# A change to a kernel

A Trainium2 kernel in raw Bass. Each change is traced through the code before it is run; then its result is given, and at the end why.

## The inputs

From the reference program:

~~~python
kernel_name = 'mk_xattn_ffn_d2_seqx_r8_9a1ffc'
~~~

The reference program's inputs, by name, type and shape:

~~~text
x: float32 [32, 128, 128]
ctx_1024: float32 [32, 128, 128]
mask_BxS2_if1: int32 [32, 128]
mask_Bx1xSxS2_ff0: float32 [32, 1, 128, 128]
L0_xattn_Wq: float32 [128, 128]
L0_xattn_bq: float32 [128]
L0_xattn_Wk: float32 [128, 128]
L0_xattn_bk: float32 [128]
L0_xattn_Wv: float32 [128, 128]
L0_xattn_bv: float32 [128]
L0_xattn_Wo: float32 [128, 128]
L0_xattn_bo: float32 [128]
L0_ffn_Ws1: float32 [128, 64]
L0_ffn_Ws2: float32 [64, 128]
L0_ffn_W1: float32 [8, 128, 64]
L0_ffn_W2: float32 [8, 64, 128]
L0_ffn_Wr: float32 [128, 8]
L1_xattn_wq: float32 [128, 16, 8]
L1_xattn_wk: float32 [128, 16, 8]
L1_xattn_wv: float32 [128, 16, 8]
L1_xattn_wo: float32 [16, 8, 128]
L1_ffn_q_w: float32 [1024, 128]
L1_ffn_k_w: float32 [1024, 128]
L1_ffn_v_w: float32 [64, 128, 128]
L1_ffn_o_w: float32 [64, 128, 128]
L1_ffn_sel_v_w: float32 [64, 128]
L1_ffn_sel_o_w: float32 [64, 128]
L1_ffn_route_scale: float32 [1]
~~~

## The kernel

This version passes the check below.

~~~python
from contextlib import ExitStack
import concourse.bass as bass
from concourse import mybir
F32 = mybir.dt.float32
F32R = mybir.dt.float32r
BF16 = mybir.dt.bfloat16
I32 = mybir.dt.int32
ALU = mybir.AluOpType
ACT = mybir.ActivationFunctionType
AX_X = mybir.AxisListType.X
P = 128
SLOT = 32
RING = 3
TAKEN = -3.0e38
MASKED = -1.0e30
EPS = 1e-5
COST = {"act": (55, 0.84), "dve": (68, 1.04), "pool": (120, 3.4), "sp": (600, 0.0), "pe": (110, 0.0)}
SLOWER = {("dve", "reciprocal"): (68, 6.4), ("pool", "tensor_tensor"): (140, 2.0),
          ("pool", "affine_select"): (127, 0.91)}
POINTER = 70.0
NOTICE = {"pe": 200.0, "act": 190.0, "dve": 180.0, "pool": 110.0, "sp": 1760.0}
OWN_NOTICE = 60.0
WINDOW = 50.0
class Step:
    def __init__(self, engine, fn, args, kw, after, sem, by, cost):
        self.engine, self.fn, self.args, self.kw = engine, fn, args, kw
        self.after, self.sem, self.by, self.cost = after, sem, by, cost
        self.signals = by > 1
        self.count = 0
        self.then = []
        self.rest = cost
        self.start = None
        self.end = None
class Engine:
    def __init__(self, eng):
        self.eng, self.queue = eng, []
    def count(self, totals):
        for s in self.queue:
            if s.signals:
                totals[s.sem.name] = totals.get(s.sem.name, 0) + s.by
                s.count = totals[s.sem.name]
    def emit(self):
        reached = {}
        for s in self.queue:
            waits = {}
            for w in s.after:
                if reached.get(w.sem.name, 0) < w.count:
                    reached[w.sem.name] = w.count
                    waits[w.sem.name] = w
            for w in sorted(waits.values(), key=lambda w: -w.end - seen(w, s)):
                self.eng.wait_ge(w.sem, w.count)
            ins = s.fn(*s.args, **s.kw)
            if s.signals:
                ins.then_inc(s.sem, s.by)
class Stage:
    def __init__(self, sems, made):
        self.sems, self.made = sems, made
        self.lines = {}
    def put(self, engine, fn, *args, after=(), sem=None, by=1, cost=None, **kw):
        for w in after:
            w.signals = True
        if cost is None:
            fixed, each = SLOWER.get((engine, fn.__name__), COST[engine])
            sizes = [a.free_size() for a in (*args, *kw.values()) if isinstance(a, bass.AP)]
            cost = fixed + each * (max(sizes) if each else 0) + POINTER * (engine != "pool" and 1 in sizes)
        s = Step(engine, fn, args, kw, list(after), sem or self.sems[engine], by, cost)
        line = self.lines.setdefault(engine, [])
        for w in {*after, *line[-1:]}:
            w.then.append(s)
        line.append(s)
        self.made.append(s)
        return s
def seen(w, s):
    return OWN_NOTICE if w.engine == s.engine else NOTICE[w.engine]
def merge(stages, made, engines):
    for s in reversed(made):
        s.rest += max((t.rest + (seen(s, t) if s in t.after else 0.0) for t in s.then), default=0.0)
    free = {e: 0.0 for e in engines}
    lines = [line[::-1] for st in stages for line in st.lines.values()]
    while lines:
        ready = []
        for line in lines:
            s = line[-1]
            if s.start is None:
                if any(w.end is None for w in s.after):
                    continue
                s.start = max((w.end + seen(w, s) for w in s.after), default=0.0)
            ready.append((max(free[s.engine], s.start), line))
        soon = min(r[0] for r in ready) + WINDOW
        start, line = max((r for r in ready if r[0] <= soon), key=lambda r: r[1][-1].rest)
        s = line.pop()
        s.end = free[s.engine] = start + s.cost
        engines[s.engine].queue.append(s)
        lines = [x for x in lines if x]
def program(nc, x_in, ctx_in, mask_in, bias_in, Wq0, bq0, Wk0, bk0, Wv0, bv0, Wo0, bo0,
            Ws1, Ws2, W1, W2, Wr, wq1, wk1, wv1, wo1, q_w, k_w, v_w, o_w, selv_w, selo_w, rscale,
            out):
    B, S, D = x_in.shape
    assert S == P and D == P
    NH, HD = wq1.shape[1], wq1.shape[2]
    NJ = P // SLOT
    NT = NH // NJ
    E0, F0 = W1.shape[0], W1.shape[2]
    NPAIR = E0 * F0 // P
    NE = 8
    H1 = v_w.shape[0] // NE
    G1 = H1 * NE
    SCALE0 = float(HD) ** -0.5
    SCALE1 = float(P) ** -0.5
    MROW0 = HD
    MROW1 = 3 * HD
    with ExitStack() as ctx:
        def sb(name, shape, dt=F32):
            return ctx.enter_context(nc.sbuf_tensor(name, shape, dt))
        def sem(name):
            return ctx.enter_context(nc.semaphore(name))
        psA = ctx.enter_context(nc.psum_tensor("psA", [P, 2, 512], F32))
        psB = ctx.enter_context(nc.psum_tensor("psB", [P, 2, 512], F32))
        psC = ctx.enter_context(nc.psum_tensor("psC", [P, 2, 1024], F32))
        ident = sb("ident", [P, P])
        ident_r = sb("ident_r", [P, P], F32R)
        ident_b = sb("ident_b", [P, P], BF16)
        causal = sb("causal", [P, P])
        minus_half = sb("minus_half", [P, 1])
        ones_r = sb("ones_r", [P, P], F32R)
        ones32 = sb("ones32", [P, SLOT])
        earlier = sb("earlier", [P, NE])
        WqS0 = sb("WqS0", [P, NH, SLOT], BF16)
        WkS0 = sb("WkS0", [P, NH, SLOT], BF16)
        Wv0b = sb("Wv0b", [P, P], BF16)
        Wo0b = sb("Wo0b", [P, P], BF16)
        bqS = sb("bqS", [P, NT], BF16)
        bkS = sb("bkS", [P, NT], BF16)
        bvb = sb("bvb", [P, P], BF16)
        bob = sb("bob", [P, P], BF16)
        Ws1s = sb("Ws1s", [P, F0])
        Ws2s = sb("Ws2s", [F0, P])
        W1s = sb("W1s", [P, E0, F0])
        W2s = sb("W2s", [P, NPAIR, P])
        Wrs = sb("Wrs", [P, E0])
        WqS1 = sb("WqS1", [P, NH, SLOT])
        WkS1 = sb("WkS1", [P, NH, SLOT])
        Wv1s = sb("Wv1s", [P, P])
        Wo1s = sb("Wo1s", [P, P])
        one_row = sb("one_row", [P, 1])
        less_q = sb("less_q", [P, 1])
        less_k = sb("less_k", [P, 1])
        selT = sb("selT", [P, 2 * G1])
        rs = sb("rs", [P, 1])
        M = sb("M", [P, H1, P])
        Vh = sb("Vh", [P, G1, P], F32R)
        Vl = sb("Vl", [P, G1, P], BF16)
        Oh = sb("Oh", [P, G1, P], F32R)
        Ol = sb("Ol", [P, G1, P], BF16)
        max_rows = sb("max_rows", [P, 1])
        x_sb = sb("x_sb", [P, 2, P])
        ctx_sb = sb("ctx_sb", [P, 2, P])
        mrow_i = sb("mrow_i", [P, 2, P], I32)
        mcol_i = sb("mcol_i", [P, 2, 1], I32)
        bias_sb = sb("bias_sb", [P, 2, P])
        ctxT = sb("ctxT", [P, 2, P])
        x2 = sb("x2", [P, 2, P])
        x3 = sb("x3", [P, 2, P])
        res = sb("res", [P, P])
        stA = sb("stA", [P, 6])
        mvA = sb("mvA", [P, 2])
        rsA = sb("rsA", [P, 1])
        xnbA = sb("xnbA", [P, P], BF16)
        xTbA = sb("xTbA", [P, P], BF16)
        ctxTb = sb("ctxTb", [P, P], BF16)
        maskq = sb("maskq", [P, P], BF16)
        keyrow = sb("keyrow", [P, P])
        keycol = sb("keycol", [P, 1])
        QKb = sb("QKb", [P, 2, NT, P], BF16)
        Qb, Kb = QKb[:, 0], QKb[:, 1]
        UA = QKb.rearrange("p n t s -> p (n t s)").bitcast(F32)
        bdA = sb("bdA", [P, NT, NJ, P], BF16)
        Qs = sb("Qs", [P, NT, P], BF16)
        Ks = sb("Ks", [P, NT, P], BF16)
        Q2 = sb("Q2", [P, NT, P], BF16)
        Vb = sb("Vb", [P, P], BF16)
        Vb2 = sb("Vb2", [P, P], BF16)
        Vaug = sb("Vaug", [P, NH, HD + 1])
        nmA = sb("nmA", [P, NT, NJ])
        MtA = sb("MtA", [P, NT, NJ, SLOT], BF16)
        PTA = sb("PTA", [P, 2, NT, P])
        rdA = sb("rdA", [P, NH])
        atb = sb("atb", [P, NH, HD], BF16)
        atTb = sb("atTb", [P, P], BF16)
        obA = sb("obA", [P, P], BF16)
        ob2 = sb("ob2", [P, P], BF16)
        x1 = sb("x1", [P, P])
        xnA = sb("xnA", [P, P])
        xTA = sb("xTA", [P, P])
        lg = sb("lg", [P, E0])
        top8 = sb("top8", [P, 8])
        gap = sb("gap", [P, 1])
        egap = sb("egap", [P, 1])
        sure = sb("sure", [P, 1])
        prob = sb("prob", [P, E0])
        hg = PTA[:, 0].rearrange("p t s -> p (t s)").rearrange("p (e f) -> p e f", e=E0)
        hT = PTA[:, 1]
        hs = sb("hs", [F0, P])
        hs2 = sb("hs2", [F0, P])
        stB = sb("stB", [P, 6])
        mvB = sb("mvB", [P, 2])
        rsB = sb("rsB", [P, 1])
        xnB = sb("xnB", [P, P])
        xTB = sb("xTB", [P, P])
        bh = sb("bh", [P, P], F32R)
        bl = sb("bl", [P, P], F32R)
        Qh1 = sb("Qh1", [P, NT, P])
        Qs1 = sb("Qs1", [P, NT, P], F32R)
        Ks1 = sb("Ks1", [P, NT, P], F32R)
        Q21 = sb("Q21", [P, NT, P], F32R)
        Vaug1 = sb("Vaug1", [P, NH, HD + 1])
        nmB = sb("nmB", [P, NT, NJ])
        MtB = sb("MtB", [P, NT, NJ, SLOT], F32R)
        PTB = sb("PTB", [P, 2, NT, P])
        rdB = sb("rdB", [P, NH])
        atB = sb("atB", [P, NH, HD])
        atTB = sb("atTB", [P, P])
        stC = sb("stC", [P, 6])
        mvC = sb("mvC", [P, 2])
        rsC = sb("rsC", [P, 1])
        xnC = sb("xnC", [P, P])
        xTC = sb("xTC", [P, P])
        xTh = sb("xTh", [P, P], F32R)
        xTl = sb("xTl", [P, P], F32R)
        xTb = sb("xTb", [P, P], BF16)
        yh = sb("yh", [P, H1, P], F32R)
        yl = sb("yl", [P, H1, P], F32R)
        nmC = sb("nmC", [P, H1])
        lessmax = sb("lessmax", [P, H1, P], F32R)
        den = sb("den", [P, H1 // NJ, P])
        rdC = sb("rdC", [P, H1])
        with nc.sbuf_tensor("PTC", [P, H1, P], F32) as PTC, nc.sbuf_tensor("v_sb", [P, H1, P], F32) as v_sb:
            pass
        ch = sb("ch", [P, H1, P], F32R)
        cl = sb("cl", [P, H1, P], F32R)
        cb_ = sb("cb", [P, H1, P], BF16)
        gp = sb("gp", [P, 2 * H1, NE])
        gt = sb("gt", [P, 2 * H1, NE])
        first = sb("first", [P, 2 * H1, NE])
        second = sb("second", [P, 2 * H1, NE])
        gp2 = sb("gp2", [P, 2 * H1, NE])
        best2 = sb("best2", [P, 2, 2 * H1])
        m1, m2 = best2[:, 0], best2[:, 1]
        r1 = sb("r1", [P, 2 * H1])
        gsum = sb("gsum", [P, 2 * H1])
        gate = sb("gate", [P, 2 * H1, NE])
        gateO = sb("gateO", [P, H1, NE])
        TE = sb("TE", [P, RING, NE // 2, P])
        DE = TE
        accO = sb("accO", [P, NE // 2, P])
        with nc.sbuf_tensor("raw", [P, 2, 1024], F32) as raw:
            pass
        bdB = sb("bdB", [P, NT, NJ, P], F32R)
        def counters(tag):
            return {e: sem(f"{e}_{tag}") for e in ("pe", "act", "dve", "pool", "sp")}
        semW, semA, semB, semC = (counters(t) for t in ("setup", "A", "B", "C"))
        s_in = [sem(f"in{k}") for k in range(2)]
        s_bias = [sem(f"bias{k}") for k in range(2)]
        s_out = [sem(f"out{k}") for k in range(2)]
        s_weights = [sem(f"weights{k}") for k in range(5)]
        s_raw = [sem(f"raw{k}") for k in range(2)]
        engines = {"pe": Engine(nc.tensor), "act": Engine(nc.scalar), "dve": Engine(nc.vector),
                   "pool": Engine(nc.gpsimd), "sp": Engine(nc.sync)}
        T, V, A, G, SY = nc.tensor, nc.vector, nc.scalar, nc.gpsimd, nc.sync
        def mm(st, o, l, r, start, stop, after=()):
            n = r.free_size()
            if l.free_size() <= SLOT:
                ns = 69.0
            elif l.dtype == F32:
                ns = max(218.0, 4 * n / 2.4)
            else:
                ns = max(107.0 if l.dtype == F32R else 56.0, n / 2.4)
            return st.put("pe", T.matmul, o, l, r, start=start, stop=stop, after=after, cost=ns)
        def over_heads(ap2, n):
            return ap2.unsqueeze(1).to_broadcast([ap2.shape[0], n, ap2.shape[1]])
        def along(ap2, n):
            return ap2.unsqueeze(2).to_broadcast([ap2.shape[0], ap2.shape[1], n])
        def f(ap):
            return ap.bitcast(F32)
        state = {}
        made = []
        W, IN, SA, SB, SC = (Stage(x, made) for x in (semW, semW, semA, semB, semC))
        def load(dst, src, s, after=(), cost=None):
            return W.put("sp", SY.dma_start, dst, src, sem=s, by=16, after=after, cost=cost)
        def wide(v, n=P):
            return v.rearrange("(a n) -> a n", a=1).to_broadcast([n, v.shape[0]])
        zi = W.put("pool", G.memset, ident[:], 0.0)
        zi2 = W.put("pool", G.affine_select, out=ident[:], in_=ident[:], compare_op=ALU.not_equal,
                    fill=1.0, base=0, pattern=[[-1, P]], channel_multiplier=1, after=[zi])
        id_r = W.put("pool", G.tensor_copy, ident_r[:], ident[:], after=[zi2])
        id_b = W.put("pool", G.tensor_copy, ident_b[:], ident[:], after=[zi2])
        zc = W.put("pool", G.memset, causal[:], 0.0)
        cq = W.put("pool", G.affine_select, out=causal[:], in_=causal[:], compare_op=ALU.is_ge,
                   fill=MASKED, base=0, pattern=[[-1, P]], channel_multiplier=1, after=[zc])
        c1 = W.put("pool", G.memset, ones32[:], 1.0)
        ones_done = W.put("act", A.activation, ones_r[:], causal[:], ACT.Identity, bias=1.0, scale=0.0,
                          after=[cq])
        c2 = W.put("pool", G.memset, minus_half[:], -0.5)
        for e in range(NE):
            c3 = W.put("pool", G.memset, earlier[:, e:e + 1], float(NE - e))
        z0 = W.put("pool", G.memset, WqS0[:], 0.0)
        z1 = W.put("pool", G.memset, WkS0[:], 0.0)
        z2 = W.put("pool", G.memset, WqS1[:], 0.0)
        z3 = W.put("pool", G.memset, WkS1[:], 0.0)
        zq = W.put("dve", V.memset, MtA[:], 0.0)
        zr = W.put("dve", V.memset, MtB[:].bitcast(F32), 0.0)
        zbd = W.put("dve", V.memset, bdA[:], 0.0)
        zv = W.put("dve", V.memset, Vaug[:, :, HD:HD + 1], 1.0)
        zv1 = W.put("dve", V.memset, Vaug1[:, :, HD:HD + 1], 1.0)
        rows3 = PTB[0:1, 0].rearrange("p t (j s) -> p t j s", j=NJ)
        w0 = W.put("dve", V.memset, rows3, 0.0)
        wa = W.put("dve", V.memset, rows3[:, 0, :, MROW1:MROW1 + 2], 1.0, after=[w0])
        wb = W.put("dve", V.memset, rows3[:, 1, :, 2 * HD:3 * HD], -1.0, after=[w0])
        wc = W.put("dve", V.memset, rows3[:, 2, :, HD:2 * HD], -1.0, after=[w0])
        wd = W.put("dve", V.memset, rows3[:, 2, :, MROW1:MROW1 + 2], 1.0, after=[w0])
        we = W.put("dve", V.memset, rows3[:, 3, :, MROW0:MROW0 + 2], 1.0, after=[w0])
        bias_rows = PTB[0:NT, 1, 0:2].rearrange("p n (j s) -> p n j s", j=NJ)
        zb = W.put("dve", V.memset, bias_rows, 0.0)
        wq0_raw = raw[:, 0, 0:P]
        wk0_raw = raw[:, 0, P:2 * P]
        wv0_raw = raw[:, 0, 2 * P:3 * P]
        wo0_raw = raw[:, 0, 3 * P:4 * P]
        wq1_raw = raw[:, 0, 4 * P:5 * P]
        wk1_raw = raw[:, 0, 5 * P:6 * P]
        bv_raw = raw[:, 0, 6 * P:7 * P]
        bo_raw = raw[:, 0, 7 * P:8 * P]
        sel_raw = raw[:, 1, 0:P]
        def loads_of(s, pairs, after=()):
            for dst, src in pairs:
                got = load(dst, src, s, after=after)
            return got
        biases_in = loads_of(s_weights[0], (
            (bias_rows[:, n, :, 0:HD], v.rearrange("(t j d) -> t j d", j=NJ, d=HD)) for n, v in enumerate((bq0, bk0))),
            after=[zb])
        attn0_in = loads_of(s_weights[1], (
            (wk0_raw, Wk0), (wq0_raw, Wq0), (wv0_raw, Wv0), (bv_raw, wide(bv0)), (wo0_raw, Wo0), (bo_raw, wide(bo0))))
        attn1_in = loads_of(s_weights[2], (
            (wk1_raw, wk1.rearrange("d n h -> d (n h)")), (wq1_raw, wq1.rearrange("d n h -> d (n h)")),
            (Wv1s[:], wv1.rearrange("d n h -> d (n h)")), (Wo1s[:], wo1.rearrange("n h d -> (n h) d"))))
        ffn0_in = loads_of(s_weights[3], (
            (Wrs[:], Wr), (W1s[:], W1.rearrange("e d f -> d e f")), (Ws1s[:], Ws1), (Ws2s[:], Ws2),
            (W2s[:], W2.rearrange("(a e) f d -> (e f) a d", a=NPAIR))))
        switch_in = loads_of(s_weights[4], (
            (sel_raw[0:G1, :], selv_w), (sel_raw[G1:2 * G1, :], selo_w), (rs[:], wide(rscale))))
        sc = W.put("act", A.activation, WqS0[:, :, 0:HD], wq0_raw.rearrange("p (n d) -> p n d", d=HD),
                   ACT.Copy, after=[attn0_in, z0])
        sc = W.put("act", A.activation, WkS0[:, :, 0:HD], wk0_raw.rearrange("p (n d) -> p n d", d=HD),
                   ACT.Copy, after=[z1])
        sc = W.put("act", A.activation, Wv0b[:], wv0_raw, ACT.Copy)
        sc = W.put("act", A.activation, Wo0b[:], wo0_raw, ACT.Copy)
        sc = W.put("act", A.activation, bvb[:], bv_raw, ACT.Copy)
        scaled0 = W.put("act", A.activation, bob[:], bo_raw, ACT.Copy)
        for r in range(3):
            sc = W.put("act", A.mul, WqS1[:, :, r * HD:(r + 1) * HD],
                       wq1_raw.rearrange("p (n d) -> p n d", d=HD), SCALE0, after=[z2, attn1_in])
            sc = W.put("act", A.activation, WkS1[:, :, r * HD:(r + 1) * HD],
                       wk1_raw.rearrange("p (n d) -> p n d", d=HD), ACT.Copy, after=[z3])
        scaled = sc
        for n in range(4):
            tr = mm(W, psA[:, 0, n:n + 1], rows3[:, n].rearrange("a j s -> a (j s)"), ones32[0:1, 0:1],
                    True, True, after=[wa, wb, wc, wd, we, c1])
        tb = mm(W, psA[:, 0, 8:8 + NT], bias_rows[:, 0].rearrange("t j s -> t (j s)"), ident[0:NT, 0:NT],
                True, True, after=[biases_in, zb, zi2])
        tb = mm(W, psA[:, 0, 16:16 + NT], bias_rows[:, 1].rearrange("t j s -> t (j s)"), ident[0:NT, 0:NT],
                True, True)
        d1 = W.put("dve", V.tensor_copy, one_row[:], psA[:, 0, 0:1], after=[tb])
        d1 = W.put("dve", V.tensor_copy, less_q[:], psA[:, 0, 1:2])
        d1 = W.put("dve", V.tensor_copy, less_k[:], psA[:, 0, 2:3])
        d0 = W.put("dve", V.tensor_copy, max_rows[:], psA[:, 0, 3:4])
        d1 = W.put("dve", V.tensor_copy, bqS[:], psA[:, 0, 8:8 + NT])
        columns_done = W.put("dve", V.tensor_scalar, bkS[:], psA[:, 0, 16:16 + NT], max_rows[:], None, ALU.add,
                   after=[d0])
        ts = W.put("pe", T.transpose, psB[:, 0, 0:P], sel_raw, ident[:], after=[switch_in, zi2])
        small_done = W.put("dve", V.tensor_copy, selT[:], psB[:, 0, 0:P], after=[ts])
        qload = load(raw[:, 0, :].rearrange("p (h d) -> p h d", h=H1),
                     q_w.rearrange("(h p) d -> p h d", p=P), s_raw[0], after=[scaled])
        kload = load(raw[:, 1, :].rearrange("p (h d) -> p h d", h=H1),
                     k_w.rearrange("(h p) d -> p h d", p=P), s_raw[1], after=[ts])
        for h in range(H1):
            mh = mm(W, psC[:, 0, h * P:(h + 1) * P], raw[:, 0, h * P:(h + 1) * P],
                    raw[:, 1, h * P:(h + 1) * P], True, True, after=[qload, kload])
        Mdone = W.put("act", A.activation, M[:].rearrange("p h d -> p (h d)"), psC[:, 0, :], ACT.Copy,
                      after=[mh])
        last_read = [Mdone, Mdone]
        cut_done = {}
        n = 0
        for name, src, hi_sb, lo_sb in (("v", v_w, Vh, Vl), ("o", o_w, Oh, Ol)):
            for h in range(H1):
                k = n % 2
                got = load(raw[:, k, :].rearrange("p (e n) -> p e n", e=NE),
                           src[h * NE:(h + 1) * NE].rearrange("e p n -> p e n"), s_raw[k],
                           after=[last_read[k]], cost=1700.0)
                for e in (h * NE, h * NE + NE // 2):
                    hsl = hi_sb[:, e:e + NE // 2, :].rearrange("p e n -> p (e n)")
                    lsl = lo_sb[:, e:e + NE // 2, :].rearrange("p e n -> p (e n)")
                    part = raw[:, k, (e - h * NE) * P:(e - h * NE + NE // 2) * P]
                    hi = W.put("act", A.activation, hsl, part, ACT.Copy, after=[got])
                    lo = W.put("dve", V.tensor_tensor, lsl, part, f(hsl), ALU.subtract, after=[hi, got])
                last_read[k] = lo
                cut_done[name, h] = lo
                n += 1
        state["bdB_zero"] = W.put("dve", V.memset, bdB[:].bitcast(F32), 0.0, after=last_read)
        def layernorm(st, x, stats, mv, rstd, dst, after):
            a = st.put("dve", V.bn_stats, stats[:], x, after=after)
            a = st.put("dve", V.bn_aggr, mv[:], stats[:], after=[a])
            p = st.put("dve", V.tensor_scalar, rstd[:], mv[:, 1:2], EPS, None, ALU.add, after=[a])
            p = st.put("pool", G.tensor_tensor, rstd[:], rstd[:], minus_half[:], ALU.pow, after=[p, c2])
            return st.put("dve", V.tensor_scalar, dst[:], x, mv[:, 0:1], rstd[:], ALU.subtract, ALU.mult,
                          after=[p])
        def since(*keys):
            return [state[k] for k in keys if k in state]
        def loads(b):
            k = b % 2
            for key, dst, src in (("x1", x_sb[:, k], x_in[b]), ("ctx", ctx_sb[:, k], ctx_in[b]),
                                  ("mask", mrow_i[:, k], wide(mask_in[b])),
                                  ("mask", mcol_i[:, k], mask_in[b].rearrange("(s a) -> s a", a=1))):
                state["in", b] = IN.put("sp", SY.dma_start, dst, src, sem=s_in[k], by=16,
                                        after=since((key, b - 2)))
        def load_bias(b):
            state["inbias", b] = IN.put("sp", SY.dma_start, bias_sb[:, b % 2], bias_in[b, 0],
                                        sem=s_bias[b % 2], by=16, after=since(("bias", b - 2)))
        def slot_blocks(slots, bd):
            for j in range(NJ):
                rows_j = slice(SLOT * j, SLOT * (j + 1))
                yield bd[rows_j, :, j, :], slots[rows_j]
        def attend(st, ps, free, Qslot, Kslot, Qwithmax, bd, kd, Mt, nm, PT, Vp, U, at, rden,
                   mask_q, mask_k, mrow, scale, ident_mm, ready, vready, key_bias=None):
            def scores(t, bank, tiles, pairs, spread_done, after):
                o = ps[:, bank, :].rearrange("p (j s) -> p j s", j=NJ)
                for n, (l, r) in enumerate(pairs):
                    mm(st, o, l, r, n == 0, False, after=after)
                return mm(st, o, tiles[:, t, :], bd[:, t], not pairs, True,
                          after=[spread_done] if pairs else [spread_done, *after])
            for t in range(NT):
                bank = t % 2
                s = scores(t, bank, Qslot, mask_q, kd, [*ready, *free[bank]])
                m = st.put("dve", V.tensor_reduce, nm[:, t, :], ps[:, bank, :].rearrange("p (j s) -> p j s", j=NJ),
                           AX_X, ALU.max, negate=True, after=[s])
                free[bank] = [m]
            hv = Mt[:, :, :, mrow]
            hi = st.put("dve", V.tensor_copy, hv, nm[:], after=[m])
            lo = st.put("dve", V.tensor_tensor, Mt[:, :, :, mrow + 1], nm[:],
                        f(hv) if Mt.dtype == F32R else hv, ALU.subtract, after=[hi])
            for t in range(NT):
                tp = mm(st, ps[:, 0, t * P:(t + 1) * P], Mt[:, t].rearrange("p j s -> p (j s)"), ident_mm,
                        True, True, after=[lo, *free[0]])
            q = f(Qslot[:]) if Qslot.dtype == F32R else Qslot[:]
            q2 = st.put("dve", V.tensor_tensor, Qwithmax[:], ps[:, 0, :].rearrange("p (t s) -> p t s", t=NT),
                        q, ALU.add, after=[tp])
            free[0] = [q2]
            for to, frm in slot_blocks(Qwithmax, bd):
                qd = st.put("dve", V.tensor_copy, to, frm, after=[q2, s],
                            cost=COST["dve"][0] + NT * P * (0.26 if bd.dtype == BF16 else 0.52))
            used = [[], []]
            for t in range(NT):
                s = scores(t, 1, Kslot, mask_k, qd, [*free[1]])
                e = st.put("act", A.activation, PT[:, t % 2].rearrange("p t s -> p (t s)"), ps[:, 1, :],
                           ACT.Exp, scale=scale, after=[s, *used[t % 2]],
                           **({} if key_bias is None else {"bias": key_bias}))
                free[1] = [e]
                if key_bias is not None:
                    e = st.put("pool", G.affine_select, out=PT[:, t % 2], in_=PT[:, t % 2],
                               compare_op=ALU.is_ge, fill=0.0, base=0, pattern=[[0, NJ], [1, P]],
                               channel_multiplier=-1, after=[e])
                for j in range(NJ):
                    pv = mm(st, ps[SLOT * j:SLOT * j + HD + 1, 0, t * P:(t + 1) * P], Vp[:, NJ * t + j, :],
                            PT[:, t % 2, j, :], True, True, after=[e, vready, *free[0]])
                used[t % 2] = [pv]
            u = st.put("act", A.activation, U, ps[:, 0, :], ACT.Copy, after=[pv])
            free[0] = [u]
            for t in range(NT):
                tp = st.put("pe", T.transpose, ps[:, 1, t * P:(t + 1) * P], U[:, t * P:(t + 1) * P], ident[:],
                            after=[u, *free[1]])
            o = ps[:, 1, :].rearrange("p (n w) -> p n w", n=NH)
            r = st.put("dve", V.reciprocal, rden[:], o[:, :, HD], after=[tp])
            a = st.put("dve", V.tensor_tensor, at[:], o[:, :, 0:HD], along(rden[:], HD), ALU.mult, after=[r])
            free[1] = [a]
            return a, s
        freeA = {0: [columns_done], 1: [columns_done]}
        freeB = {0: [small_done], 1: []}
        freeC = [[[Mdone], [Mdone]], [[Mdone], [Mdone]]]
        s_bdA, s_bdB = sem("bdA"), sem("bdB")
        def stage_a(b):
            st = SA
            k = b % 2
            x = x_sb[:, k]
            loaded = state["in", b]
            mk = st.put("pool", G.tensor_scalar, keyrow[:], mrow_i[:, k], 0, MASKED, ALU.is_le, ALU.mult,
                        after=[loaded, cq, *since(("maskused", b - 1))])
            mk1 = st.put("pool", G.tensor_scalar, keycol[:], mcol_i[:, k], 0, MASKED, ALU.is_le, ALU.mult)
            mk2 = st.put("pool", G.tensor_tensor, maskq[:], keyrow[:], causal[:], ALU.add, after=[mk])
            state["mask", b] = mk1
            n = layernorm(st, x, stA, mvA, rsA, xnbA, [loaded])
            tc = st.put("pe", T.transpose, psA[:, 1, 0:P], ctx_sb[:, k], ident[:], after=[loaded, zi2, *freeA[1]])
            state["ctx", b] = tc
            cb = st.put("act", A.activation, ctxTb[:], psA[:, 1, 0:P], ACT.Copy, after=[tc])
            cc = st.put("act", A.activation, ctxT[:, k], psA[:, 1, 0:P], ACT.Copy,
                        after=since(("ctxTused", b - 2)))
            state["ctxT", b] = cc
            wq = WqS0[:].rearrange("p n s -> p (n s)")
            wk = WkS0[:].rearrange("p n s -> p (n s)")
            for t in range(NT):
                kk = mm(st, psA[:, 1, t * P:(t + 1) * P], wk[:, t * P:(t + 1) * P], ctxTb[:], True, True,
                        after=[cc, scaled0])
            kb = st.put("act", A.activation, Kb.rearrange("p t s -> p (t s)"), psA[:, 1, :], ACT.Copy,
                        after=[kk])
            ks = st.put("pool", G.tensor_tensor, Ks[:], Kb, along(bkS[:], P), ALU.add, after=[kb, columns_done])
            for to, frm in slot_blocks(Ks, bdA):
                kd = st.put("sp", SY.dma_start, to, frm, sem=s_bdA, by=16,
                            after=[ks, zbd, *since(("bdA", b - 1))])
            v = mm(st, psA[:, 1, 0:P], ctxTb[:], Wv0b[:], True, True, after=[kb])
            vb = st.put("act", A.activation, Vb[:], psA[:, 1, 0:P], ACT.Copy, after=[v])
            vb2 = st.put("pool", G.tensor_tensor, Vb2[:], Vb[:], bvb[:], ALU.add, after=[vb, scaled0])
            va = st.put("act", A.activation, Vaug[:, :, 0:HD], Vb2[:].rearrange("p (n d) -> p n d", d=HD), ACT.Copy,
                        after=[vb2, zv])
            psb = psA[:, 0, 0:64].bitcast(BF16)
            tp = st.put("pe", T.transpose, psb, xnbA[:], ident_b[:], after=[n, id_b, *freeA[0]])
            c = st.put("act", A.activation, xTbA[:], psb, ACT.Copy, after=[tp])
            for t in range(NT):
                q = mm(st, psA[:, 0, t * P:(t + 1) * P], wq[:, t * P:(t + 1) * P], xTbA[:], True, True, after=[c])
            qb = st.put("act", A.activation, Qb.rearrange("p t s -> p (t s)"), psA[:, 0, :], ACT.Copy,
                        after=[q])
            qs = st.put("pool", G.tensor_tensor, Qs[:], Qb, along(bqS[:], P), ALU.add, after=[qb])
            free = {0: [qb], 1: [vb]}
            a, bd_read = attend(st, psA, free, Qs, Ks, Q2, bdA, kd, MtA, nmA, PTA, Vaug, UA, atb, rdA,
                       [(ident_b[:], over_heads(maskq[:], NT))], [], MROW0, SCALE0, ident_b[:], [qs, mk2, zq], va,
                       keycol[:])
            state["bdA", b] = bd_read
            tp = st.put("pe", T.transpose, psA[:, 1, 0:64].bitcast(BF16), atb[:].rearrange("p n d -> p (n d)"),
                        ident_b[:], after=[a, *free[1]])
            state["maskused", b] = tp
            c = st.put("act", A.activation, atTb[:], psA[:, 1, 0:64].bitcast(BF16), ACT.Copy, after=[tp])
            o = mm(st, psA[:, 0, 0:P], atTb[:], Wo0b[:], True, True, after=[c, *free[0]])
            ob = st.put("act", A.activation, obA[:], psA[:, 0, 0:P], ACT.Copy, after=[o])
            o2 = st.put("dve", V.tensor_tensor, ob2[:], obA[:], bob[:], ALU.add, after=[ob])
            xx = st.put("dve", V.tensor_tensor, x1[:], x, ob2[:], ALU.add, after=[o2])
            state["x1", b] = xx
            n = layernorm(st, x1[:], stA, mvA, rsA, xnA, [xx])
            tp = st.put("pe", T.transpose, psA[:, 1, 0:P], xnA[:], ident[:], after=[n])
            xt = st.put("act", A.activation, xTA[:], psA[:, 1, 0:P], ACT.Copy, after=[tp])
            rl = mm(st, psA[:, 0, 0:E0], xTA[:], Wrs[:], True, True, after=[xt, ffn0_in])
            l = st.put("dve", V.tensor_copy, lg[:], psA[:, 0, 0:E0], after=[rl])
            t8 = st.put("dve", V.max, top8[:], lg[:], after=[l])
            gp_ = st.put("dve", V.tensor_tensor, gap[:], top8[:, 1:2], top8[:, 0:1], ALU.subtract, after=[t8])
            hid = mm(st, psA[:, 1, :], xTA[:], W1s[:].rearrange("p e f -> p (e f)"), True, True)
            sh = mm(st, psA[0:F0, 0, 0:P], Ws1s[:], xTA[:], True, True, after=[l])
            eg = st.put("act", A.activation, egap[:], gap[:], ACT.Exp, after=[gp_])
            r_ = st.put("act", A.activation, hs[:], psA[0:F0, 0, 0:P], ACT.Relu, after=[sh])
            r2_ = st.put("act", A.activation, hs2[:], hs[:], ACT.Square, after=[r_])
            su = st.put("dve", V.tensor_scalar, sure[:], egap[:], 1.0, 1.0, ALU.add, ALU.is_equal, after=[eg])
            pr = st.put("dve", V.tensor_scalar, prob[:], lg[:], top8[:, 0:1], sure[:], ALU.is_equal, ALU.mult,
                        after=[su])
            hgs = st.put("dve", V.scalar_tensor_tensor, hg, psA[:, 1, :].rearrange("p (e f) -> p e f", e=E0),
                         0.0, along(prob[:], F0), ALU.max, ALU.mult, after=[pr, hid])
            hgf = hg.rearrange("p e f -> p (e f)")
            for a_ in range(NPAIR):
                tp = st.put("pe", T.transpose, psA[:, 1, a_ * P:(a_ + 1) * P], hgf[:, a_ * P:(a_ + 1) * P],
                            ident[:], after=[hgs])
            hq = st.put("act", A.activation, hT.rearrange("p a s -> p (a s)"), psA[:, 1, :], ACT.Square,
                        after=[tp])
            mm(st, psA[:, 0, 0:P], hs2[:], Ws2s[:], True, False, after=[r2_])
            for a_ in range(NPAIR):
                y = mm(st, psA[:, 0, 0:P], hT[:, a_, :], W2s[:, a_, :], False, a_ == NPAIR - 1, after=[hq])
            xo = st.put("dve", V.tensor_tensor, x2[:, k], psA[:, 0, 0:P], x1[:], ALU.add,
                        after=[y, *since(("x2used", b - 2))])
            state["x2", b] = xo
            freeA[0], freeA[1] = [xo], [hq]
        def stage_b(b):
            st = SB
            k = b % 2
            x = x2[:, k]
            loaded = state["inbias", b]
            b0 = st.put("act", A.activation, bh[:], bias_sb[:, k], ACT.Copy, after=[loaded, *since(("biasused", b - 1))])
            b1 = st.put("pool", G.tensor_tensor, bl[:], bias_sb[:, k], f(bh[:]), ALU.subtract, after=[b0])
            state["bias", b] = b1
            wq = WqS1[:].rearrange("p n s -> p (n s)")
            wk = WkS1[:].rearrange("p n s -> p (n s)")
            Qh1f = Qh1[:].rearrange("p t s -> p (t s)")
            for t in range(NT):
                kk = mm(st, psB[:, 1, t * P:(t + 1) * P], wk[:, t * P:(t + 1) * P], ctxT[:, k], True, True,
                        after=[scaled, state["ctxT", b], *freeB[1]])
            kh = st.put("act", A.activation, Qh1f.bitcast(F32R), psB[:, 1, :], ACT.Identity, bias=one_row[:],
                        after=[kk, columns_done])
            k2 = st.put("dve", V.scalar_tensor_tensor, Ks1[:].rearrange("p t s -> p (t s)"), Qh1f, less_k[:],
                        psB[:, 1, :], ALU.mult, ALU.add, after=[kh])
            for to, frm in slot_blocks(Ks1, bdB):
                kd = st.put("sp", SY.dma_start, f(to), f(frm), sem=s_bdB, by=16,
                            after=[k2, state["bdB_zero"], *since(("bdB", b - 1))])
            v = mm(st, psB[:, 1, 0:P], ctxT[:, k], Wv1s[:], True, True, after=[k2, attn1_in])
            state["ctxTused", b] = v
            va = st.put("act", A.activation, Vaug1[:, :, 0:HD],
                        psB[:, 1, 0:P].rearrange("p (n d) -> p n d", d=HD), ACT.Copy, after=[v, zv1])
            n = layernorm(st, x, stB, mvB, rsB, xnB, [state["x2", b]])
            tp = st.put("pe", T.transpose, psB[:, 0, 0:P], xnB[:], ident[:], after=[n, zi2, *freeB[0]])
            c = st.put("act", A.activation, xTB[:], psB[:, 0, 0:P], ACT.Copy, after=[tp])
            for t in range(NT):
                q = mm(st, psB[:, 0, t * P:(t + 1) * P], wq[:, t * P:(t + 1) * P], xTB[:], True, True, after=[c])
            qh = st.put("act", A.activation, Qh1f.bitcast(F32R), psB[:, 0, :], ACT.Copy, after=[q, k2])
            q2 = st.put("dve", V.scalar_tensor_tensor, Qs1[:].rearrange("p t s -> p (t s)"), Qh1f, less_q[:],
                        psB[:, 0, :], ALU.mult, ALU.add, after=[qh])
            free = {0: [q2], 1: [va]}
            a, bd_read = attend(st, psB, free, Qs1, Ks1, Q21, bdB, kd, MtB, nmB, PTB, Vaug1, Qh1f, atB, rdB,
                       [(ident_r[:], over_heads(bh[:], NT)), (ident_r[:], over_heads(bl[:], NT))],
                       [(bh[:], over_heads(ident_r[:], NT)), (bl[:], over_heads(ident_r[:], NT))],
                       MROW1, 1.0, ident_r[:], [q2, b1, id_r, zr], va)
            state["bdB", b] = bd_read
            tp = st.put("pe", T.transpose, psB[:, 1, 0:P], atB[:].rearrange("p n d -> p (n d)"), ident[:],
                        after=[a, *free[1]])
            state["biasused", b] = tp
            c = st.put("act", A.activation, atTB[:], psB[:, 1, 0:P], ACT.Copy, after=[tp])
            o = mm(st, psB[:, 0, 0:P], atTB[:], Wo1s[:], True, True, after=[c, *free[0]])
            xo = st.put("dve", V.tensor_tensor, x3[:, k], psB[:, 0, 0:P], x, ALU.add,
                        after=[o, *since(("x3used", b - 2))])
            state["x2used", b] = xo
            state["x3", b] = xo
            freeB[0], freeB[1] = [xo], [c]
        turn = [0]
        parity = [0]
        def pair():
            p = turn[0] % 2
            turn[0] += 1
            return psC[:, p], p
        def experts(lhs, w_hi, w_lo, h, g_of, gates_ready, after):
            st = SC
            i = parity[0] % RING
            parity[0] += 1
            ps, p = pair()
            for half in (1, 0):
                o = ps[:, 512 * half:512 * half + 512]
                e0 = h * NE + half * (NE // 2)
                wh = w_hi[:, e0:e0 + NE // 2].rearrange("p e n -> p (e n)")
                wl = w_lo[:, e0:e0 + NE // 2].rearrange("p e n -> p (e n)")
                mm(st, o, lhs[0], wh, True, False, after=[*after, *freeC[p][half]])
                mm(st, o, lhs[1], wh, False, False)
                z = mm(st, o, lhs[2], wl, False, True)
                if half:
                    z1_ = z
            te = []
            for e in range(NE // 2):
                te.append(st.put("act", A.activation, TE[:, i, e], ps[:, 512 + e * P:512 + (e + 1) * P],
                                 ACT.Copy, scale=g_of(h, e + NE // 2),
                                 after=[z1_, gates_ready, *since(("fe", i))]))
            for e in range(NE // 2):
                de = st.put("dve", V.scalar_tensor_tensor, DE[:, i, e], ps[:, e * P:(e + 1) * P],
                            g_of(h, e), TE[:, i, e], ALU.mult, ALU.add,
                            after=[z, te[e], gates_ready, *since(("fe", i))])
            freeC[p][:] = [de], [te[-1]]
            state["de", i] = de
            return i, de
        def head(b):
            st = SC
            k = b % 2
            x = x3[:, k]
            n = layernorm(st, x, stC, mvC, rsC, xnC, [state["x3", b]])
            yield
            ps, p = pair()
            tp = st.put("pe", T.transpose, ps[:, 0:P], xnC[:], ident[:], after=[n, zi2, *freeC[p][0]])
            h_ = st.put("act", A.activation, xTh[:], ps[:, 0:P], ACT.Copy, after=[tp])
            c = st.put("act", A.activation, xTC[:], ps[:, 0:P], ACT.Copy)
            xb_ = st.put("act", A.activation, xTb[:], ps[:, 0:P], ACT.Copy)
            l_ = st.put("dve", V.tensor_tensor, xTl[:], ps[:, 0:P], f(xTh[:]), ALU.subtract, after=[h_, xb_])
            gl = mm(st, ps[:, 512:512 + 2 * G1], xTC[:], selT[:], True, True,
                    after=[c, small_done, *freeC[p][1]])
            gpf = gp[:].rearrange("p g e -> p (g e)")
            e_ = st.put("act", A.activation, gpf, ps[:, 512:512 + 2 * G1], ACT.Exp, scale=-1.0, after=[gl])
            freeC[p][:] = [l_], [e_]
            g = st.put("dve", V.tensor_scalar, gpf, gpf, -1.0, -1.0, ALU.mult, ALU.add, after=[e_])
            yield
            ps, p = pair()
            for h in range(H1):
                y = mm(st, ps[:, h * P:(h + 1) * P], M[:, h], xTC[:], True, True, after=[c, Mdone, *freeC[p][h // 4]])
                if h % 4 == 3:
                    i = h // 4
                    yhf = yh[:, 4 * i:4 * i + 4].rearrange("p h s -> p (h s)")
                    ylf = yl[:, 4 * i:4 * i + 4].rearrange("p h s -> p (h s)")
                    yy = st.put("act", A.activation, yhf, ps[:, 512 * i:512 * i + 512], ACT.Copy, after=[y])
                    yx = st.put("dve", V.tensor_tensor, ylf, ps[:, 512 * i:512 * i + 512], f(yhf), ALU.subtract,
                                after=[yy])
                    freeC[p][i] = [yx]
            g = st.put("dve", V.tensor_reduce, m1, gp[:], AX_X, ALU.max, after=[g])
            def first_best(src, best, dst, after):
                a = st.put("dve", V.tensor_tensor, gt[:], src[:], along(best, NE), ALU.is_equal, after=after)
                a = st.put("dve", V.tensor_tensor, gt[:], gt[:], over_heads(earlier[:], 2 * H1), ALU.mult,
                           after=[a, c3])
                a = st.put("dve", V.tensor_reduce, r1[:], gt[:], AX_X, ALU.max, after=[a])
                return st.put("dve", V.tensor_tensor, dst[:], gt[:], along(r1[:], NE), ALU.is_equal, after=[a])
            g = first_best(gp, m1, first, [g])
            yield
            ps, p = pair()
            for h in range(H1):
                s = mm(st, ps[:, h * P:(h + 1) * P], yh[:, h], xTh[:], True, True, after=[yy, *freeC[p][h // 4]])
            g = st.put("dve", V.scalar_tensor_tensor, gp2[:].rearrange("p g e -> p (g e)"),
                       first[:].rearrange("p g e -> p (g e)"), TAKEN, gpf, ALU.mult, ALU.add, after=[g])
            g = st.put("dve", V.tensor_reduce, m2, gp2[:], AX_X, ALU.max, after=[g])
            g = first_best(gp2, m2, second, [g])
            dg = []
            for i in range(H1 // 4):
                four = slice(4 * i, 4 * i + 4)
                nm = st.put("dve", V.tensor_reduce, nmC[:, four],
                            ps[:, 512 * i:512 * i + 512].rearrange("p (h s) -> p h s", h=4), AX_X,
                            ALU.max, negate=True, after=[s])
                dg.append(st.put("pool", G.tensor_tensor, lessmax[:, four], over_heads(ident[:], 4),
                                 along(nmC[:, four], P), ALU.mult, after=[nm, *since(("lessmax", b - 1))]))
                freeC[p][i] = [nm]
            both = best2[:].rearrange("p n g -> p (n g)")
            q = st.put("dve", V.reciprocal, both, both, after=[g])
            q = st.put("dve", V.tensor_tensor, gsum[:], m1, m2, ALU.add, after=[q])
            q = st.put("dve", V.tensor_scalar, gsum[:], gsum[:], -1e-9, None, ALU.min, after=[q])
            q = st.put("dve", V.reciprocal, gsum[:], gsum[:], after=[q])
            q = st.put("dve", V.tensor_scalar, gsum[:], gsum[:], rs[:], None, ALU.mult, after=[q, switch_in])
            q1 = st.put("dve", V.tensor_tensor, m1, m1, gsum[:], ALU.mult, after=[q])
            q2 = st.put("dve", V.tensor_tensor, m2, m2, gsum[:], ALU.mult, after=[q])
            q1 = st.put("pool", G.tensor_tensor, first[:], first[:], along(m1, NE), ALU.mult, after=[q2])
            q2 = st.put("pool", G.tensor_tensor, second[:], second[:], along(m2, NE), ALU.mult)
            gt_ = st.put("pool", G.tensor_tensor, gate[:], first[:], second[:], ALU.add, after=[q1, q2])
            yield
            ps, p = pair()
            for i in range(H1 // 4):
                o = ps[:, 512 * i:512 * i + 512]
                yhf = yh[:, 4 * i:4 * i + 4].rearrange("p h s -> p (h s)")
                ylf = yl[:, 4 * i:4 * i + 4].rearrange("p h s -> p (h s)")
                mm(st, o, xTh[:], yhf, True, False, after=[*freeC[p][i]])
                mm(st, o, xTh[:], ylf, False, False, after=[yx])
                mm(st, o, xTl[:], yhf, False, False)
                s = mm(st, o, ones_r[:], lessmax[:, 4 * i:4 * i + 4].rearrange("p h s -> p (h s)"), False, True,
                       after=[dg[i], ones_done])
                ex = st.put("act", A.activation, PTC[:, 4 * i:4 * i + 4].rearrange("p h s -> p (h s)"), o,
                            ACT.Exp, scale=SCALE1, after=[s])
                freeC[p][i] = [ex]
            state["lessmax", b] = ex
            state["C", b] = ex, xb_, gt_
        def values(b):
            st = SC
            ex, xb_, gt_ = state["C", b]
            summed = []
            for h in range(H1):
                i, de = experts((xTh[:], xTl[:], xTb[:]), Vh, Vl, h, lambda h, e: gate[:, h, e:e + 1], gt_,
                                [cut_done["v", h], xb_])
                fe = st.put("pool", G.tensor_tensor, DE[:, i, 0:2], DE[:, i, 0:2], DE[:, i, 2:4], ALU.add, after=[de])
                vv = st.put("pool", G.tensor_tensor, v_sb[:, h], DE[:, i, 0], DE[:, i, 1], ALU.add, after=[fe])
                state["fe", i] = vv
                summed.append(vv)
                yield
                if h == 4:
                    ps, p = pair()
                    for hh in range(H1):
                        j, t = hh % NJ, hh // NJ
                        dn = mm(st, ps[SLOT * j:SLOT * (j + 1), t * P:(t + 1) * P], ones32[:], PTC[:, hh], True, True,
                                after=[ex, c1, *freeC[p][0]])
                    dc = st.put("act", A.activation, den[:].rearrange("p t s -> p (t s)"), ps[:, 0:H1 // NJ * P],
                                ACT.Copy, after=[dn])
                    for t in range(H1 // NJ):
                        dn = st.put("pe", T.transpose, ps[:, 512 + t * P:512 + (t + 1) * P], den[:, t], ident[:],
                                    after=[dc, *freeC[p][1]])
                    rd = st.put("dve", V.reciprocal, rdC[:],
                                ps[:, 512:512 + H1 * SLOT].rearrange("p (h s) -> p h s", s=SLOT)[:, :, 0],
                                after=[dn])
                    go = st.put("dve", V.tensor_tensor, gateO[:], gate[:, H1:2 * H1], along(rdC[:], NE), ALU.mult,
                                after=[rd, gt_])
                    freeC[p][:] = [dc], [rd]
            cut = []
            ps, p = pair()
            for h in range(H1):
                o = mm(st, ps[:, h * P:(h + 1) * P], v_sb[:, h], PTC[:, h], True, True, after=[summed[h], *freeC[p][h // 4]])
                if h % 4 == 3:
                    i = h // 4
                    chf = ch[:, 4 * i:4 * i + 4].rearrange("p h s -> p (h s)")
                    clf = cl[:, 4 * i:4 * i + 4].rearrange("p h s -> p (h s)")
                    cbf = cb_[:, 4 * i:4 * i + 4].rearrange("p h s -> p (h s)")
                    cx = st.put("act", A.activation, chf, ps[:, 512 * i:512 * i + 512], ACT.Copy, after=[o])
                    cz = st.put("act", A.activation, cbf, f(chf), ACT.Copy, after=[cx])
                    cy = st.put("dve", V.tensor_tensor, clf, ps[:, 512 * i:512 * i + 512], f(chf), ALU.subtract,
                                after=[cx])
                    freeC[p][i] = [cy]
                    cut.append([cy, cz])
            state["context", b] = go, cut
        def output(b):
            st = SC
            k = b % 2
            x = x3[:, k]
            go, cut = state["context", b]
            for h in range(H1):
                i, de = experts((ch[:, h], cl[:, h], cb_[:, h]), Oh, Ol, h, lambda h, e: gateO[:, h, e:e + 1], go,
                                [*cut[h // 4], cut_done["o", h]])
                if h:
                    before = accO[:] if h > 1 else DE[:, first_i]
                    fe = st.put("pool", G.tensor_tensor, accO[:], before, DE[:, i], ALU.add,
                                after=[de, *([fe] if h > 1 else since("accOread"))])
                    state["fe", i] = fe
                    if h == 1:
                        state["fe", first_i] = fe
                else:
                    first_i = i
                yield
            fe = st.put("pool", G.tensor_tensor, accO[:, 0:2], accO[:, 0:2], accO[:, 2:4], ALU.add, after=[fe])
            fe = st.put("pool", G.tensor_tensor, accO[:, 0], accO[:, 0], accO[:, 1], ALU.add, after=[fe])
            rr = st.put("pool", G.tensor_tensor, res[:], accO[:, 0], x, ALU.add,
                        after=[fe, *since(("stored", b - 1))])
            state["x3used", b] = state["accOread"] = rr
            state["stored", b] = st.put("sp", SY.dma_start, out[b], res[:], sem=s_out[k], by=16, after=[rr])
        def run(parts, count=None):
            n = 0
            while n != count and next(parts, parts) is not parts:
                n += 1
        def stage_c(b):
            if b == 0:
                nxt = head(0)
                run(nxt)
            body = values(b)
            nxt = head(b + 1) if b + 1 < B else iter(())
            run(body, 6)
            run(nxt, 1)
            run(body)
            tail = output(b)
            for some in (2, 1, 3):
                run(tail, some)
                run(nxt, 1)
            run(tail)
            run(nxt)
        loads(0)
        for i in range(B + 2):
            if i + 1 < B:
                loads(i + 1)
            if i < B:
                load_bias(i)
                stage_a(i)
            if 0 <= i - 1 < B:
                stage_b(i - 1)
            if 0 <= i - 2 < B:
                stage_c(i - 2)
        merge([IN, SC, SA, SB, W], made, engines)
        end = [state["stored", b] for b in range(max(0, B - 2), B)]
        totals = {}
        for e in engines.values():
            e.count(totals)
        block = ctx.enter_context(nc.Block())
        @block.tensor
        def _(eng):
            engines["pe"].emit()
        @block.scalar
        def _(eng):
            engines["act"].emit()
        @block.vector
        def _(eng):
            engines["dve"].emit()
        @block.gpsimd
        def _(eng):
            engines["pool"].emit()
        @block.sync
        def _(eng):
            engines["sp"].emit()
            for s in end:
                eng.wait_ge(s.sem, s.count)
_INS = ["x", "ctx_1024", "mask_BxS2_if1", "mask_Bx1xSxS2_ff0", "L0_xattn_Wq", "L0_xattn_bq", "L0_xattn_Wk",
        "L0_xattn_bk", "L0_xattn_Wv", "L0_xattn_bv", "L0_xattn_Wo", "L0_xattn_bo", "L0_ffn_Ws1", "L0_ffn_Ws2",
        "L0_ffn_W1", "L0_ffn_W2", "L0_ffn_Wr", "L1_xattn_wq", "L1_xattn_wk", "L1_xattn_wv", "L1_xattn_wo",
        "L1_ffn_q_w", "L1_ffn_k_w", "L1_ffn_v_w", "L1_ffn_o_w", "L1_ffn_sel_v_w", "L1_ffn_sel_o_w",
        "L1_ffn_route_scale"]
def kernel(**inputs):
    import numpy as np
    import concourse.bacc as bacc
    from concourse.bass_utils import run_bass_kernel_spmd
    nc = bacc.Bacc("TRN2", target_bir_lowering=False, num_devices=1)
    arrays, args = {}, []
    for name in _INS:
        a = np.ascontiguousarray(inputs[name])
        arrays[f"in_{name}"] = a
        args.append(nc.dram_tensor(f"in_{name}", a.shape, mybir.dt.from_np(a.dtype), kind="ExternalInput").ap())
    shape = inputs["x"].shape
    args.append(nc.dram_tensor("out_0", shape, F32, kind="ExternalOutput").ap())
    program(nc, *args)
    r = run_bass_kernel_spmd(nc, [arrays], core_ids=[0])
    return r.results[0]["out_0"]
~~~

## The check

Each version is built for the chip and then run in the instruction-level simulator with its race detector on. The run must end, and the outputs must be finite and agree with the reference within bounds. A version can fail by a data race, a semaphore race, a deadlock, NaN or inf, wrong values, a read of memory that it has not written, or a refusal by the build. The simulator fills memory that was never written with NaN and refuses most reads of bytes that still belong to an earlier tile.

## Change 1, to the kernel above

~~~diff
--- before.py
+++ after.py
@@ -490,7 +490,7 @@
             k = b % 2
             x = x_sb[:, k]
             loaded = state["in", b]
-            mk = st.put("pool", G.tensor_scalar, keyrow[:], mrow_i[:, k], 0, MASKED, ALU.is_le, ALU.mult,
+            mk = st.put("dve", V.tensor_scalar, keyrow[:], mrow_i[:, k], 0, MASKED, ALU.is_le, ALU.mult,
                         after=[loaded, cq, *since(("maskused", b - 1))])
             mk1 = st.put("pool", G.tensor_scalar, keycol[:], mcol_i[:, k], 0, MASKED, ALU.is_le, ALU.mult)
             mk2 = st.put("pool", G.tensor_tensor, maskq[:], keyrow[:], causal[:], ALU.add, after=[mk])
~~~

### Trace

1. The diff has one hunk, in `stage_a`.
   - `mk`, the `tensor_scalar` that makes `keyrow` from `mrow_i[:, k]`, moves from `"pool", G` to `"dve", V`.
   - Its `after` list stays: `loaded`, `cq`, `("maskused", b - 1)`. The lines of `mk1` and `mk2` are unchanged.
   - Buffers touched: `keyrow`, `mrow_i`, and through its neighbours `mcol_i`, `keycol`, `maskq`. Semaphores: `s_in[k]`, the setup counter of pool, the A counters of pe, dve and pool.

2. Is the new operand pair legal on VectorE? The input is an int32 SBUF tile [128,128], the output fp32 in SBUF, and both scalars are immediates. There is no PSUM operand and only one tensor input. The Trainium skill says VectorE computes in fp32 and converts integer operands, so a 0/1 mask is exact. This closes.

3. Does `mk2` still see `keyrow`? It has `after=[mk]`; `put` sets `mk.signals = True`, so `mk` increments dve_A and Pool waits for that count. It also reads `causal`, written by Pool's `cq`; `mk` waits for `cq` and `mk2` waits for `mk`, so that order carries. Closed by `after=[mk]`.

4. Can `mk(b)` overwrite `keyrow` or let `maskq` be overwritten too soon? `mk(b)` waits for `maskused` of b-1, a PE transpose after `a`, which follows the scores that needed `mk2(b-1)`. Both the `keyrow` read and the PE reads of `maskq` are finished. Closed.

5. Is `mrow_i[:, k]` reloaded while DVE may still read it? `loads(b)` waits on `("mask", b - 2)`, now a Pool step that does not follow `mk`. But the first load in the same SP line waits for `("x1", b - 2)`, a DVE step later in the same stage line than `mk(b-2)`. VectorE is strict FIFO and completion of the x1 addition comes after `mk`. For b=2 the SP queue has passed x1(0) before issuing the mask loads. Closed.

6. Who now makes `mk1` wait? Its line is `mk1 = st.put("pool", G.tensor_scalar, keycol[:], mcol_i[:, k], 0, MASKED, ALU.is_le, ALU.mult)`, with no `after`. Before, `mk` stood just ahead of it in the Pool line and carried the wait on `s_in[k]`. `emit` only writes waits for `s.after`, so `mk1` itself emits none.

7. Does some earlier Pool instruction wait for the load, directly or through another engine? At b=0 `mk1` is the first entry in stage A's Pool line. In `merge` an empty `after` gives `s.start = 0.0`, so it is placeable from time 0 among the setup memsets. Those set-up Pool steps wait only on Pool steps (`zi`, `zi2`, `zc`). The layernorm's Pool `pow`, which would inherit `loaded` through DVE, comes after `mk1` in this line. `mk2`, which inherits it through `mk`, comes after as well. Nothing orders `mk1(0)` behind the DMA.

8. When does the DMA land? `mcol_i[:, 0]` is the fourth load of `loads(0)` on SP, completing with `by=16` on `s_in[0]`. The Trainium skill puts the fixed cost of a DMA at about 2 µs and says that only the full semaphore count means the data landed. The Pool read of `mcol_i[:, 0]` and this write are unordered, and the read likely comes first.

9. Later trips: at b=1 the preceding Pool steps of stage A include `affine_select` steps waiting for the stage 0 exponentials; none names `s_in[1]`, so again no stage A step ahead of the read of `mcol_i[:, 1]` on Pool names its load. At b=2 the load waits for `mk1(0)`, but `mk1(2)` does not wait for the load.

10. Does `keycol` itself get overwritten early? `mk1(b)` follows in Pool's line the `affine_select` of t=NT-1 for b-1, which waited for the last Exp reading `keycol`. That hazard closes. Readers of `keycol` (Exp) come after scores that need `mk2`; `mk2` is behind `mk1` on Pool, and each Q7 core works on its own partitions, so that side is not the fault.

11. Could there be a deadlock? `merge` emits in an order consistent with every `after`, and `mk` depends on nothing later. No cycle.

12. Weighing: the certain fault is the unordered pair, the DMA write of `mcol_i` against Pool's `mk1` read, present from b=0 on any schedule. The bytes read are int32, so an unwritten fill compares as an integer and gives a finite `keycol`; wrong masking or an unwritten read are secondary. The forecast is a data race on `mcol_i`.

Verdict before the run: it fails with a data race (chance of passing: 3 in 100).

### Result

The version read memory that it had not written, or went out of bounds.

~~~text
RuntimeError: Attempt to read data for sbuf tensor mcol_i (id: 45) accessed memory that's uninitialized
~~~

## Trying a fix

Steps 6 to 8 found it: `mk1` lost its wait on `loaded`. The message's `mcol_i` (id 45) is the tile that `mk1` reads before its load lands; it surfaced as the unwritten read that step 12 called secondary. `mk1` must name `loaded` itself.

~~~diff
--- before.py
+++ after.py
@@ -493,5 +493,6 @@
             mk = st.put("dve", V.tensor_scalar, keyrow[:], mrow_i[:, k], 0, MASKED, ALU.is_le, ALU.mult,
                         after=[loaded, cq, *since(("maskused", b - 1))])
-            mk1 = st.put("pool", G.tensor_scalar, keycol[:], mcol_i[:, k], 0, MASKED, ALU.is_le, ALU.mult)
+            mk1 = st.put("pool", G.tensor_scalar, keycol[:], mcol_i[:, k], 0, MASKED, ALU.is_le, ALU.mult,
+                         after=[loaded])
             mk2 = st.put("pool", G.tensor_tensor, maskq[:], keyrow[:], causal[:], ALU.add, after=[mk])
             state["mask", b] = mk1
~~~

`loaded` is the last of the four loads, so its count covers `mcol_i` on every trip. The new wait cannot form a cycle, since the loads of b wait only on steps of b-2. The later increments of `s_in[k]` follow `x1` of b-2, which follows `mk2` and so `mk1`'s wait. `keycol` stays guarded by the earlier `affine_select`. The remaining risk is a hidden fault in `mk` on VectorE, whose orders through `mk2` and `maskused` appear complete. Chance of passing: 93 in 100.

The patched version passed the check.

The run confirms that a wait on `loaded` in `mk1` cures the fault on every trip, and that `mk` on VectorE passes together with it; the patched version was not run on a chip. The patch keeps the whole change. The added wait is no more order than the read of `mcol_i` needs, since the original `mk1` had the same wait through the Pool queue.

## Why change 1 failed

The deciding rule comes from the code: a wait exists only where a step's own `after` or an earlier step on the same queue carries it, since `emit` takes waits from `s.after` alone. Before the change, `mk` stood ahead on the Pool queue and its wait on `s_in[k]` held back `mk1` too. A chip can be harmed as well: the Trainium skill's DMA page says that only the full count means the data landed, so `keycol`, the bias of the Exp, could come from stale mask bytes.

The trace in hindsight. Steps 6 to 8 reached the real cause, and step 8 even says "the read likely comes first". Step 12 then chose the class wrongly: it forecast a data race and called "an unwritten read" secondary. The stated check already had the evidence. A read of memory not yet written fails there, and batch 0 is the first use of `mcol_i`, so a read placed before the load meets bytes that nothing has written. That the fill would compare as a finite int32 does not matter, since the simulator refused the read.

Step 9 holds in that no stage A step ahead of the later reads of `mcol_i` on the Pool queue names `s_in`, and for batch 1 those Pool steps may run long after the load. Step 5 holds too, and not only through the VectorE queue: `x1` follows `mk` through `mk2` and the scores. Step 7's claim about the setup steps holds for the printed Pool lines.

To carry over. When an instruction moves to another engine, look at the later instructions left on the old queue: one whose own `after` does not cover all that it reads or overwrites may have lived on the moved wait. If the first trip's read then precedes the first write, expect an uninitialized-read report rather than a race.
